# A change to a kernel

A Trainium2 kernel in raw Bass. Each change is traced through the code before it is run; then its result is given, and at the end why.

## The inputs

The reference program's inputs, by name, type and shape:

~~~text
x: float32 [16, 112, 112, 96]
L0_conv_qkv_w: float32 [96, 288]
L0_conv_qkv_b: float32 [288]
L0_conv_proj_w: float32 [96, 96]
L0_conv_proj_b: float32 [96]
L0_conv_rel_bias: float32 [169, 3]
L0_conv_ln1_g: float32 [96]
L0_conv_ln1_b: float32 [96]
L0_conv_ln2_g: float32 [96]
L0_conv_ln2_b: float32 [96]
L0_conv_fc1_w: float32 [96, 384]
L0_conv_fc1_b: float32 [384]
L0_conv_fc2_w: float32 [384, 96]
L0_conv_fc2_b: float32 [96]
L1_conv_dw_kernel: float32 [3, 3, 1, 96]
L1_conv_dw_bias: float32 [96]
L1_conv_pw_kernel: float32 [1, 1, 96, 96]
L1_conv_pw_bias: float32 [96]
L1_conv_gamma: float32 [96]
L1_conv_beta: float32 [96]
L1_conv_moving_mean: float32 [96]
L1_conv_moving_var: float32 [96]
~~~

## The kernel

This version passes the check below. Parts that the changes do not touch are left out, as marked.

~~~python
from contextlib import ExitStack
import numpy as np
import concourse.bass as bass
from concourse import mybir
ALU = mybir.AluOpType
ACT = mybir.ActivationFunctionType
F32 = mybir.dt.float32
AX_X = mybir.AxisListType.X
WS, SHIFT = 7, 3
NT = WS * WS
HW, C, HEADS = 112, 96, 3
HD = C // HEADS
NWIN = HW // WS
TOK = WS * HW
PT_ = WS * NWIN
HALF = TOK // 2
HID = 4 * C
MC = HID // 128
PAIRS = NWIN // 2
PAIR = 64 + NT
SLOTS = HEADS * PAIRS
QUADS = PAIRS // 2
HALVES = ((0, 4), (4, 3))
SCALE = float(HD) ** -0.5
LN_EPS, BN_EPS = 1e-4, 1e-3
MASKED = -100.0
MAP_W = HW + 2
AREA = 10
AREAS = 6
TOP_ROWS, LOW_ROWS = 5, 2
ACT_NORM = HALVES[0][1]
BIAS_LOADS = NT + 1
UNROLL = 4
def swin_conv_kernel(nc, x, qkv_w, qkv_b, proj_w, proj_b, rel_bias_rt, ln1_g, ln1_b, ln2_g, ln2_b,
                     fc1_w, fc1_b, fc2_w, fc2_b, dw_kernel, dw_bias, pw_kernel, pw_bias, gamma, beta,
                     moving_mean, moving_var, eye, rolled_eye, mask, head_blocks, out):
    B = x.shape[0]
    NS = B * NWIN
    x_chunks = x.rearrange("b h (c j) f -> (b h c) (j f)", j=WS)
    out_rows = out.rearrange("b h w f -> (b h) w f")
    def nth(strip, tiles, tile):
        if strip > NS - 1:
            return tiles * NS
        return tiles * strip + tile + 1
    def wait(eng, sem, count):
        if count <= 0:
            return
        eng.wait_ge(sem, count)
    def has(strip):
        return 0 <= strip < NS
    def steps(eng, step, first=-2):
        for t in range(first, NS + 4):
            step(t, t % UNROLL)
    def area_of_strip(s):
        image, k = divmod(s, NWIN)
        if k == 0:
            return (4 + image % 2) * AREA
        return (3 if k == NWIN - 1 else k % 3) * AREA
    def area_below_strip(s):
        image, k = divmod(s, NWIN)
        return area_of_strip(image * NWIN + (k + 1) % NWIN)
    with ExitStack() as ctx:
        def sb(name, *shape):
            return ctx.enter_context(nc.sbuf_tensor(name, list(shape), F32))
        def sem(name):
            return ctx.enter_context(nc.semaphore(name))
        ident = sb("ident", 128, 128)
        roll = sb("roll", PT_, PT_)
        table = sb("table", 128, 2, SLOTS, NT)
        wqkv = sb("wqkv", C, 3 * C)
        wproj = sb("wproj", C + 1, C)
        w1 = sb("w1", C, HID)
        w2 = sb("w2", 128, MC, C)
        wpw = sb("wpw", C + 1, C)
        taps = sb("taps", C, 9)
        cols = sb("cols", C, 8)
        bqkv = sb("bqkv", C, 3)
        bfc1 = sb("bfc1", 128, MC)
        minus_half = sb("minus_half", 128, WS)
        table_load = sb("table_load", 1, 2)
        x_in = sb("x_in", PT_, 4, WS, C)
        xn = sb("xn", PT_, WS, C)
        x1 = sb("x1", PT_, WS, C)
        x1n = sb("x1n", PT_, WS, C)
        o_tile = sb("o_tile", HW, 2, WS, C)
        xT = sb("xT", C, TOK)
        qT = sb("qT", C, TOK)
        kT = sb("kT", C, TOK)
        prob = sb("prob", 128, SLOTS, 64)
        vw = sb("vw", 128, 2, QUADS, 2, C)
        probT = sb("probT", PAIR, HEADS, QUADS, PAIR)
        attnT = sb("attnT", C + 1, NT, NWIN)
        x1T = sb("x1T", C, TOK)
        hT = sb("hT", 128, MC, TOK)
        acc = sb("acc", C + 1, 2, WS, HW)
        ymap = sb("ymap", C, AREAS * AREA, MAP_W)
# ... lines 97 to 103 left out
        bank = [ctx.enter_context(nc.psum_tensor(f"bank{i}", [128, 512], F32)) for i in range(8)]
        const_loaded, rows_loaded = sem("const_loaded"), sem("rows_loaded")
        bias_loaded, row_moved = sem("bias_loaded"), sem("row_moved")
        pool_cleared, dve_set, pe_set, pool_set = sem("pool_cleared"), sem("dve_set"), sem("pe_set"), sem("pool_set")
        dve_cleared, row_step = sem("dve_cleared"), sem("row_step")
        x_loaded = [sem(f"x_loaded{i}") for i in range(4)]
        out_stored = [sem(f"out_stored{i}") for i in range(2)]
        xt_psum, q_psum, k_psum, v_psum = sem("xt_psum"), sem("q_psum"), sem("k_psum"), sem("v_psum")
        s_psum, pt_psum, o_psum, proj_psum = sem("s_psum"), sem("pt_psum"), sem("o_psum"), sem("proj_psum")
        x1t_psum, h_psum, y_psum = sem("x1t_psum"), sem("h_psum"), sem("y_psum")
        pw_psum = sem("pw_psum")
        xt_ready, q_ready, k_copied, exp_done = sem("xt_ready"), sem("q_ready"), sem("k_copied"), sem("exp_done")
        pt_ready, o_ready, x1t_ready = sem("pt_ready"), sem("o_ready"), sem("x1t_ready")
        h_ready, ymap_ready, out_ready = sem("h_ready"), sem("ymap_ready"), sem("out_ready")
        xn_ready, x1n_ready = sem("xn_ready"), sem("x1n_ready")
        s_biased, max_ready, sum_done, rec_ready = sem("s_biased"), sem("max_ready"), sem("sum_done"), sem("rec_ready")
        v_ready, x1_ready = sem("v_ready"), sem("x1_ready")
        stats_done = [sem("stats1_done"), sem("stats2_done")]
        parts_done = [sem("parts1_done"), sem("parts2_done")]
        halves_done = [sem("halves1_done"), sem("halves2_done")]
        ln_ready = [sem("ln1_ready"), sem("ln2_ready")]
        tap_done = sem("tap_done")
# ... lines 126 to 132 left out
        qkv_raw = hT[0:C, 2, C:4 * C]
        proj_row = hT[0:1, 2, 4 * C:5 * C]
        w1_raw = x1T[:, 0:HID]
        rows = x1[0:1].rearrange("p j f -> p (j f)")
# ... lines 137 to 144 left out
        def _(sp):
            const = [
                (ident[:], eye), (roll[:], rolled_eye), (maskt, mask),
                (qkv_raw, qkv_w), (wproj[0:C], proj_w), (w1_raw, fc1_w),
                (w2[:], fc2_w.rearrange("(m p) n -> p m n", p=128)),
                (pw_raw, pw_kernel.rearrange("a b i o -> (a b i) o")),
                (taps[:], dw_kernel),
                (bqkv[:], qkv_b),
                (bfc1[:], fc1_b),
            ] + [(cols[:, i:i + 1], v.rearrange("(f u) -> f u", u=1))
                 for i, v in enumerate((ln1_g, ln1_b, ln2_g, ln2_b, fc2_b, dw_bias, gamma, moving_var))]
            for dst, src in const:
                sp.dma_start(dst, src).then_inc(const_loaded, 16)
            for dst, src in ((proj_b_row, proj_b), (pw_b_row, pw_bias), (beta_row, beta),
                             (mean_row, moving_mean)):
                sp.dma_start(dst, src.rearrange("(u f) -> u f", u=1)).then_inc(rows_loaded, 16)
            def load(t, phase):
                s = t + 3
                if not has(s):
                    return
                slot = (phase + 3) % UNROLL
                wait(sp, x1_ready, nth(t - 1, 2, 1))
                image, k = s // NWIN, s % NWIN
                first = (image * HW + k * WS + SHIFT) * NWIN
                wrapped = (image * HW + (k + 1) % NWIN * WS) * NWIN
                top = (WS - SHIFT) * NWIN
                dst = x_in[:, slot].rearrange("p j f -> p (j f)")
                sp.dma_start(dst[0:top], x_chunks[first:first + top]).then_inc(x_loaded[slot], 16)
                sp.dma_start(dst[top:PT_], x_chunks[wrapped:wrapped + PT_ - top]).then_inc(x_loaded[slot], 16)
            def store(t, phase):
                i = t - 4
                if not has(i):
                    return
                slot = phase % 2
                wait(sp, out_ready, nth(i, 2, 1))
                image, k = i // NWIN, (i + 1) % NWIN
                top = image * HW + k * WS + 2
                low = image * HW + (k + 1) % NWIN * WS
                for row, at, n in ((top, 0, TOP_ROWS), (low, TOP_ROWS, LOW_ROWS)):
                    sp.dma_start(out_rows[row:row + n].rearrange("r w f -> w r f"),
                                 o_tile[:, slot, at:at + n]).then_inc(out_stored[slot], 16)
            def step(t, phase):
                load(t, phase)
                store(t, phase)
            load(-3, 1)
            load(-2, 2)
            sp.wait_ge(dve_set, 6)
            sp.dma_start(wproj[C:C + 1], proj_row).then_inc(row_moved, 16)
            sp.wait_ge(dve_set, 11)
            sp.dma_start(wpw[C:C + 1], pw_row).then_inc(row_moved, 16)
            sp.wait_ge(pool_cleared, 1)
            side = 2 * WS - 1
            for jx in range(WS):
                for ry in range(WS):
                    n = jx * WS + ry
                    src = rel_bias_rt[:, WS - 1 - jx:side - jx, WS - 1 - ry:side - ry]
                    sp.dma_start(bias0[n:n + 1], src).then_inc(bias_loaded, 16)
            sp.wait_ge(bias_loaded, 16 * NT)
            sp.dma_start(bias0[64:64 + NT], bias0[0:NT]).then_inc(bias_loaded, 16)
            sp.wait_ge(dve_cleared, 2)
            steps(sp, step, first=-1)
            stores = [(NS + 1) // 2, NS // 2]
            sp.wait_ge(out_stored[1], 32 * stores[0])
            sp.wait_ge(out_stored[0], 32 * stores[1])
        @block.tensor
        def _(pe):
            pe.wait_ge(dve_cleared, 1)
            pe.wait_ge(const_loaded, 16 * 19)
            pe.wait_ge(rows_loaded, 16 * 4)
            for i in range(3):
                pe.matmul(bank[0][0:C, i:i + 1], qkv_raw[:, i * C:(i + 1) * C], cols[:, 1:2], start=True, stop=True)
            for m in range(MC):
                pe.matmul(bank[1][:, m:m + 1], w1_raw[:, m * 128:(m + 1) * 128], cols[:, 3:4], start=True, stop=True)
            pe.matmul(bank[2][0:1, 0:C], cols[:, 5:6], pw_raw, start=True, stop=True).then_inc(pe_set, 1)
            pe.wait_ge(dve_set, 3)
            pe.matmul(bank[3][0:1, 0:C], bqkv[:, 2:3], wproj[0:C], start=True, stop=True).then_inc(pe_set, 1)
            pe.wait_ge(dve_set, 10)
            pe.matmul(bank[4][0:C, 0:C], ones, bn_diag, start=True, stop=True).then_inc(pe_set, 1)
            pe.wait_ge(dve_set, 12)
            pe.wait_ge(row_moved, 32)
            pe.wait_ge(pool_cleared, 2)
            pe.wait_ge(dve_cleared, 2)
            def scores(t):
                if not has(t):
                    return
                wait(pe, q_ready, nth(t, 2, 1))
                wait(pe, k_copied, nth(t, 2, 1))
                wait(pe, pt_ready, nth(t - 1, 3, 0))
                wait(pe, ymap_ready, nth(t - 2, 2, 0))
                wait(pe, out_ready, nth(t - 5, 2, 1))
                for p in range(PAIRS):
                    for side in range(2):
                        at = slice((2 * p + side) * NT, (2 * p + side + 1) * NT)
                        for h in range(HEADS):
                            hp = slice(h * HD, (h + 1) * HD)
                            mm = pe.matmul(bank[h][64 * side:64 * side + NT, p * NT:(p + 1) * NT],
                                           qT[hp, at], kT[hp, at], start=True, stop=True)
                mm.then_inc(s_psum, 1)
            def queries_keys(t):
                if not has(t + 1):
                    return
                wait(pe, xt_ready, nth(t + 1, 2, 1))
                for u in range(2):
                    pe.matmul(bank[3 + u][0:C, 0:HALF], wqkv[:, 0:C], xT[:, u * HALF:(u + 1) * HALF],
                              start=True, stop=True).then_inc(q_psum, 1)
                for u in range(2):
                    wait(pe, x1_ready, nth(t - 1, 2, u))
                    pe.matmul(bank[5 + u][0:C, 0:HALF], wqkv[:, C:2 * C], xT[:, u * HALF:(u + 1) * HALF],
                              start=True, stop=True).then_inc(k_psum, 1)
            def values(t, i):
                if not has(t + 1):
                    return
                if i == 0:
                    wait(pe, ymap_ready, nth(t - 2, 2, 1))
                else:
                    wait(pe, q_ready, nth(t + 1, 2, 0))
                for q in range(2 * i, 2 * i + 2):
                    for side in range(2):
                        for odd in range(2):
                            w = 4 * q + 2 * odd + side
                            at = (2 * (q % 2) + side) * C
                            mm = pe.matmul(bank[(7, 3)[i]][64 * odd:64 * odd + NT, at:at + C],
                                           xT[:, w * NT:(w + 1) * NT], wqkv[:, 2 * C:], start=True, stop=True)
                mm.then_inc(v_psum, 1)
            def turn_x1(t):
                if not has(t - 1):
                    return
                wait(pe, x1n_rest, nth(t - 1, 1, 0))
                for i, (js, b) in enumerate(((range(4, 7), 0), (range(0, 4), 1))):
                    if i == 1:
                        wait(pe, x1n_ready, nth(t - 1, 1, 0))
                    wait(pe, s_biased, nth(t, 3, i))
                    if not has(t):
                        wait(pe, (pt_ready, ymap_ready)[i], (nth(t - 1, 3, 0), nth(t - 2, 2, 0))[i])
                    for a, j in enumerate(js):
                        mm = pe.transpose(bank[b][0:C, a * PT_:(a + 1) * PT_], x1n[:, j, :], ident[0:PT_, 0:PT_])
                    mm.then_inc(x1t_psum, 1)
            def hidden(t, half):
                if not has(t - 1):
                    return
                for i in range(MC * half, MC * (half + 1)):
                    m = i % MC
                    first, n = ((0, 4), (4, 3))[half]
                    if m == 0:
                        wait(pe, x1t_ready, nth(t - 1, 2, 1 - half))
                    if i < 2:
                        wait(pe, k_copied, nth(t + 1, 2, i))
                    elif i == 2:
                        wait(pe, x1t_ready, nth(t - 1, 2, 0))
                    else:
                        wait(pe, h_ready, nth(t - 1, 6, i - 3))
                    pe.matmul(bank[(5, 6, 0)[m]][:, 0:n * PT_], w1[:, m * 128:(m + 1) * 128],
                              x1T[:, first * PT_:(first + n) * PT_], start=True, stop=True).then_inc(h_psum, 1)
            def second_layer(t, half):
                if not has(t - 1):
# ... lines 300 to 302 left out
                if half == 0:
                    wait(pe, x1t_ready, nth(t - 1, 2, 1))
                    wait(pe, x1_ready, nth(t - 1, 2, 1))
                else:
                    wait(pe, v_ready, nth(t + 1, 2, 0))
# ... lines 308 to 311 left out
                for m in range(MC):
                    wait(pe, h_ready, nth(t - 1, 6, 3 * half + m))
                    mm = pe.matmul(bank[b][0:C, 0:n * PT_], w2[:, m, :], hT[:, m, first * PT_:(first + n) * PT_],
                                   start=False, stop=(m == MC - 1))
                mm.then_inc(y_psum, 1)
            prob_flat = prob[0:PAIR].rearrange("p a m -> p (a m)")
            def turn_probs(t, h):
# ... lines 319 to 323 left out
                else:
                    wait(pe, out_ready, nth(t - 4, 2, 0))
                    wait(pe, q_ready, nth(t + 1, 2, 1))
                for q in range(QUADS):
                    mm = pe.transpose(bank[(0, 3, 4)[h]][0:PAIR, q * PAIR:(q + 1) * PAIR],
                                      prob_flat[:, (h * PAIRS + 2 * q) * 64:][:, 0:PAIR],
                                      ident[0:PAIR, 0:PAIR])
                mm.then_inc(pt_psum, 1)
            def weigh_values(t, phase, h):
                if h == 0:
                    wait(pe, v_ready, nth(t, 2, 1))
                    wait(pe, h_ready, nth(t - 1, 6, 4))
                wait(pe, pt_ready, nth(t, 3, h))
                for q in range(QUADS):
                    for side in range(2):
                        for odd in range(2):
                            rows = slice(64 * odd, 64 * odd + NT)
                            at = (2 * q + side) * NT
                            mm = pe.matmul(bank[5 + odd][h * HD:(h + 1) * HD, at:at + NT],
                                           vw[rows, phase % 2, q, side, h * HD:(h + 1) * HD],
                                           probT[rows, h, q, 64 * side:64 * side + NT], start=True, stop=True)
                if h == HEADS - 1:
                    mm.then_inc(o_psum, 1)
            def turn_x(t):
                if not has(t + 2):
                    return
                wait(pe, xn_ready, nth(t + 2, 1, 0))
                wait(pe, xn_rest, nth(t + 2, 1, 0))
                for i, (js, perm, b) in enumerate(((range(3, 7), ident[0:PT_, 0:PT_], 3), (range(0, 3), roll[:], 4))):
                    wait(pe, pt_ready, nth(t, 3, i + 1))
                    wait(pe, q_ready, nth(t + 1, 2, i))
                    wait(pe, v_ready, nth(t + 1, 2, 1))
                    wait(pe, out_ready, nth(t - 4, 2, 0))
                    for a, j in enumerate(js):
                        mm = pe.transpose(bank[b][0:C, a * PT_:(a + 1) * PT_], xn[:, j, :], perm)
                    mm.then_inc(xt_psum, 1)
            def pointwise(t, phase, i):
                if not has(t - 4):
# ... lines 362 to 365 left out
                if i == 0:
                    wait(pe, tap_done, nth(t - 4, 9, 8))
                    wait(pe, q_ready, nth(t + 1, 2, 1))
                else:
                    wait(pe, s_biased, nth(t, 3, 2))
                for a in range(n):
                    mm = pe.matmul(bank[(4, 2)[i]][0:HW, a * C:(a + 1) * C], acc[:, phase % 2, first + a, :], wpw[:],
                                   start=True, stop=True)
                mm.then_inc(pw_psum, 1)
            def project(t):
                if not has(t):
                    return
                wait(pe, o_ready, nth(t, 1, 0))
                for i, (first, n, b) in enumerate(((0, 4, 5), (4, 3, 6))):
                    for a in range(n):
                        j = first + a
                        col = j - SHIFT if j >= SHIFT else j - SHIFT + WS
                        mm = pe.matmul(bank[b][0:PT_, a * C:(a + 1) * C],
                                       attnT[:, col * WS:(col + 1) * WS, :], wproj[:],
                                       start=True, stop=True)
                    mm.then_inc(proj_psum, 1)
            def step(t, phase):
                scores(t)
                queries_keys(t)
                values(t, 0)
                values(t, 1)
                turn_x1(t)
                pointwise(t, phase, 0)
                hidden(t, 0)
                hidden(t, 1)
                second_layer(t, 0)
                second_layer(t, 1)
                if has(t):
                    for h in range(HEADS):
                        turn_probs(t, h)
                    for h in range(HEADS):
                        weigh_values(t, phase, h)
                turn_x(t)
                pointwise(t, phase, 1)
                project(t)
            steps(pe, step)
        @block.scalar
        def _(act):
            act.wait_ge(dve_set, 12)
            act.wait_ge(pool_cleared, 2)
            act.wait_ge(dve_cleared, 2)
            def exps(t, g):
                if not has(t):
                    return
                wait(act, shifted, nth(t, 3, g))
                p = prob[:, g * PAIRS:(g + 1) * PAIRS, 0:NT]
                act.activation(p, p, ACT.Exp).then_inc(exp_done, 1)
            def queries(t):
                if not has(t + 1):
                    return
                wait(act, s_psum, nth(t, 1, 0))
                for u in range(2):
                    wait(act, q_psum, nth(t + 1, 2, u))
                    act.activation(qT[:, u * HALF:(u + 1) * HALF], bank[3 + u][0:C, 0:HALF], ACT.Identity,
                                   bias=bqkv[:, 0:1], scale=SCALE).then_inc(q_ready, 1)
            def keys(t, u):
                if not has(t + 1):
                    return
                wait(act, s_psum, nth(t, 1, 0))
                wait(act, k_psum, nth(t + 1, 2, u))
                act.activation(kT[:, u * HALF:(u + 1) * HALF], bank[5 + u][0:C, 0:HALF], ACT.Identity,
                               bias=bqkv[:, 1:2]).then_inc(k_copied, 1)
            def outputs(t, phase, i):
                if not has(t - 4):
                    return
                slot = phase % 2
                first, n = HALVES[i]
                if i == 0:
                    wait(act, out_stored[slot], 32 * ((t - 4) // 2))
                wait(act, pw_psum, nth(t - 4, 2, i))
                act.copy(o_tile[:, slot, first:first + n],
                         bank[(4, 2)[i]][0:HW, 0:n * C].rearrange("p (r f) -> p r f", r=n)).then_inc(out_ready, 1)
            def normalise(which, s, dst, src, ready):
                b = ln[which]
                wait(act, scale_ready[which], nth(s, 1, 0))
                for j in range(ACT_NORM):
                    last = act.activation(dst[:, j], src[:, j], ACT.Identity, bias=b["offset"][:, j:j + 1],
                                          scale=b["rstd"][:, j:j + 1])
                last.then_inc(ready, 1)
            def x1_turned(t):
                if not has(t - 1):
                    return
                wait(act, h_psum, nth(t - 2, 6, 5))
                for i, (first, n, b) in enumerate(((4, 3, 0), (0, 4, 1))):
                    wait(act, x1t_psum, nth(t - 1, 2, i))
                    act.copy(x1T[:, first * PT_:(first + n) * PT_], bank[b][0:C, 0:n * PT_]).then_inc(x1t_ready, 1)
            def gelus(t):
                if not has(t - 1):
                    return
                wait(act, y_psum, nth(t - 2, 2, 1))
                for i in range(2 * MC):
                    half, m = i // MC, i % MC
                    first, n = ((0, 4), (4, 3))[half]
                    wait(act, h_psum, nth(t - 1, 6, i))
                    act.activation(hT[:, m, first * PT_:(first + n) * PT_], bank[(5, 6, 0)[m]][:, 0:n * PT_],
                                   ACT.Gelu_apprx_tanh, bias=bfc1[:, m:m + 1]).then_inc(h_ready, 1)
            def probs_turned(t, h):
                if not has(t):
                    return
                wait(act, o_psum, nth(t - 1, 1, 0))
                wait(act, pt_psum, nth(t, 3, h))
                act.copy(probT[:, h].rearrange("p q n -> p (q n)"), bank[(0, 3, 4)[h]][0:PAIR, 0:QUADS * PAIR])\
                    .then_inc(pt_ready, 1)
            def attention_out(t):
                if not has(t):
# ... lines 476 to 489 left out
            def x_turned(t, i):
                if not has(t + 2):
                    return
                first, n, b = ((0, 4, 3), (4, 3, 4))[i]
                wait(act, v_psum, nth(t + 1, 2, 1))
                wait(act, xt_psum, nth(t + 2, 2, i))
                src = bank[b][0:C, 0:n * PT_].rearrange("p (n w) -> p n w", w=NWIN)
                dst = xT[:].rearrange("p (w n) -> p n w", w=NWIN)[:, first * WS:(first + n) * WS, :]
                act.copy(dst, src).then_inc(xt_ready, 1)
            def into_map(t, half):
# ... lines 500 to 513 left out
                for r0, nr, row in parts:
                    dst = ymap[:, row:row + nr, 1:1 + HW].rearrange("p r (c j) -> p j r c", j=WS)
                    last = act.activation(dst[:, first:first + n], src[:, :, r0:r0 + nr, :], ACT.Relu,
                                          bias=cols[:, 4:5])
                last.then_inc(ymap_ready, 1)
            def step(t, phase):
                if has(t - 1):
                    act.activation(table_load[:, 1:2], table_load[:, 0:1], ACT.Gelu_apprx_tanh)
                queries(t)
                keys(t, 0)
                keys(t, 1)
                if has(t - 1):
                    wait(act, x1t_psum, nth(t - 2, 2, 1))
                    normalise(1, t - 1, x1n, x1, x1n_ready)
                x1_turned(t)
                outputs(t, phase, 0)
                gelus(t)
                for g in range(3):
                    exps(t, g)
                if has(t + 2):
                    wait(act, xt_psum, nth(t + 1, 2, 1))
                    normalise(0, t + 2, xn, x_in[:, (phase + 2) % UNROLL], xn_ready)
                into_map(t, 0)
                for h in range(HEADS):
                    probs_turned(t, h)
                into_map(t, 1)
                attention_out(t)
                outputs(t, phase, 1)
                x_turned(t, 0)
                x_turned(t, 1)
            steps(act, step)
        @block.vector
        def _(dve):
            dve.memset(attnT[C:C + 1], 1.0)
            dve.memset(acc[C:C + 1], 1.0)
            dve.memset(ones, 1.0).then_inc(dve_set, 1)
            for b in (0, 1, 2, 3, 7):
                last = dve.memset(bank[b][:], 0.0)
            last.then_inc(dve_cleared, 1)
            dve.memset(ymap[:], 0.0).then_inc(dve_cleared, 1)
            dve.wait_ge(const_loaded, 16 * 19)
            dve.wait_ge(rows_loaded, 16 * 4)
            dve.wait_ge(pe_set, 1)
            dve.tensor_tensor(bfc1[:], bank[1][:, 0:MC], bfc1[:], ALU.add).then_inc(dve_set, 1)
            dve.tensor_tensor(bqkv[:], bank[0][0:C, 0:3], bqkv[:], ALU.add).then_inc(dve_set, 1)
            dve.wait_ge(dve_set, 3)
            dve.tensor_scalar(bqkv[:, 0:1], bqkv[:, 0:1], SCALE, None, ALU.mult).then_inc(dve_set, 1)
            dve.tensor_scalar(wqkv[:], qkv_raw, cols[:, 0:1], None, ALU.mult).then_inc(dve_set, 1)
            dve.wait_ge(pe_set, 2)
            dve.tensor_tensor(proj_row, bank[3][0:1, 0:C], proj_b_row, ALU.add).then_inc(dve_set, 1)
            dve.tensor_scalar(w1[:], w1_raw, cols[:, 2:3], None, ALU.mult).then_inc(dve_set, 1)
            dve.tensor_scalar(var_eps, cols[:, 7:8], BN_EPS, None, ALU.add).then_inc(dve_set, 1)
            dve.wait_ge(pool_set, 1)
            dve.tensor_tensor(bn_factor, inv_std, cols[:, 6:7], ALU.mult).then_inc(dve_set, 1)
            dve.wait_ge(dve_set, 9)
            dve.tensor_scalar(bn_diag, ident[0:C, 0:C], bn_factor, None, ALU.mult).then_inc(dve_set, 1)
            dve.tensor_tensor(row_a, bank[2][0:1, 0:C], pw_b_row, ALU.add).then_inc(row_step, 1)
            dve.wait_ge(row_step, 1)
            dve.tensor_tensor(row_b, row_a, mean_row, ALU.subtract).then_inc(row_step, 1)
            dve.wait_ge(row_step, 2)
            dve.wait_ge(pe_set, 3)
            dve.tensor_tensor(row_a, row_b, bank[4][0:1, 0:C], ALU.mult).then_inc(row_step, 1)
            dve.wait_ge(row_step, 3)
            dve.tensor_tensor(pw_row, row_a, beta_row, ALU.add).then_inc(dve_set, 1)
            dve.tensor_tensor(wpw[0:C], bank[4][0:C, 0:C], pw_raw, ALU.mult).then_inc(dve_set, 1)
            dve.wait_ge(dve_set, 12)
            dve.wait_ge(dve_cleared, 2)
            dve.wait_ge(pool_cleared, 2)
            dve.wait_ge(row_moved, 32)
            def build_table():
                dve.wait_ge(bias_loaded, 16 * BIAS_LOADS)
                slots = table[:].rearrange("p l (h q) m -> p l h q m", h=HEADS)
                for last_strip in range(2):
                    for first, n, last_pair in ((0, PAIRS - 1, 0), (PAIRS - 1, 1, 1)):
                        m = maskt[:, last_strip, last_pair].unsqueeze(1).broadcast_to([128, n, NT])
                        for h in range(HEADS):
                            b = bias0[:, h * NT:(h + 1) * NT].unsqueeze(1).broadcast_to([128, n, NT])
                            last = dve.tensor_tensor(slots[:, last_strip, h, first:first + n], b, m, ALU.add)
                last.then_inc(dve_set, 1)
                dve.wait_ge(dve_set, 13)
            def add_bias(t, phase, g):
                if not has(t):
                    return
                at = slice(g * PAIRS, (g + 1) * PAIRS)
                if g == 0:
                    wait(dve, pt_psum, nth(t - 1, 3, 2))
                wait(dve, s_psum, nth(t, 1, 0))
                bias = table[:, 1 if t % NWIN == NWIN - 1 else 0]
                dve.tensor_tensor(prob[:, at, 0:NT],
                                  bank[g][:, 0:PAIRS * NT].rearrange("p (a m) -> p a m", m=NT),
                                  bias[:, at], ALU.add).then_inc(s_biased, 1)
            def find_max(t, g):
                if not has(t):
                    return
                at = slice(g * PAIRS, (g + 1) * PAIRS)
                wait(dve, s_biased, nth(t, 3, g))
                dve.tensor_reduce(smax[:, at], prob[:, at, 0:NT], AX_X, ALU.max).then_inc(max_ready, 1)
            def add_up(t, g):
                if not has(t):
                    return
                at = slice(g * PAIRS, (g + 1) * PAIRS)
                wait(dve, exp_done, nth(t, 3, g))
                dve.tensor_reduce(ssum[:, at], prob[:, at, 0:NT], AX_X, ALU.add).then_inc(sum_done, 1)
                wait(dve, sum_done, nth(t, 3, g))
                dve.reciprocal(srec[:, at], ssum[:, at]).then_inc(rec_ready, 1)
            def tap(t, phase, i):
                c = t - 3
# ... lines 621 to 631 left out
                for row, at, n in parts:
# ... lines 633 to 636 left out
                    else:
                        last = dve.scalar_tensor_tensor(out=dst, in0=src, scalar=taps[:, i:i + 1], in1=dst,
                                                        op0=ALU.mult, op1=ALU.add)
                last.then_inc(tap_done, 1)
            def values(t, phase, i):
                if not has(t + 1):
                    return
                wait(dve, o_psum, nth(t - 1, 1, 0))
                wait(dve, v_psum, nth(t + 1, 2, i))
                dve.tensor_copy(vw[:, (phase + 1) % 2, 2 * i:2 * i + 2].rearrange("p q s f -> p (q s f)"),
                                bank[(7, 3)[i]][:, 0:4 * C]).then_inc(v_ready, 1)
            def norm_stats(which, s, src, eps):
                b = ln[which]
                for j in range(WS):
                    last = dve.bn_stats(b["stats"][:, j], src[:, j])
                last.then_inc(stats_done[which], 1)
                st = b["stats"]
                wait(dve, stats_done[which], nth(s, 1, 0))
                dve.tensor_tensor(b["sum"][:], st[:, :, 1], st[:, :, 4], ALU.add)
                dve.tensor_tensor(b["diff"][:], st[:, :, 1], st[:, :, 4], ALU.subtract)
                dve.tensor_tensor(b["dev"][:], st[:, :, 2], st[:, :, 5], ALU.add).then_inc(parts_done[which], 1)
                wait(dve, parts_done[which], nth(s, 1, 0))
                dve.tensor_scalar(b["minus_mean"][:], b["sum"][:], -0.5, None, ALU.mult)
# ... lines 660 to 666 left out
            def norm_x(t, phase):
                if not has(t + 2):
                    return
                slot = (phase + 2) % UNROLL
                wait(dve, xn_ready, nth(t + 1, 1, 0))
                wait(dve, xn_rest, nth(t + 1, 1, 0))
                wait(dve, x_loaded[slot], 32 * ((t + 2) // UNROLL + 1))
                norm_stats(0, t + 2, x_in[:, slot], LN_EPS)
            def add_x(t, phase):
# ... lines 676 to 680 left out
                for i, (first, n, b) in enumerate(((0, 4, 5), (4, 3, 6))):
                    wait(dve, proj_psum, nth(t, 2, i))
                    js = slice(first, first + n)
                    dve.tensor_tensor(x1[:, js], bank[b][0:PT_, 0:n * C].rearrange("p (j f) -> p j f", j=n),
                                      x_in[:, phase, js], ALU.add).then_inc(x1_ready, 1)
                wait(dve, x1_ready, nth(t, 2, 1))
                norm_stats(1, t, x1, LN_EPS)
            def step(t, phase):
                for g in range(3):
                    add_bias(t, phase, g)
                for g in range(3):
                    find_max(t, g)
                tap(t, phase, 0)
                tap(t, phase, 1)
                values(t, phase, 0)
                tap(t, phase, 2)
                values(t, phase, 1)
                norm_x(t, phase)
                if t == -1:
                    build_table()
                tap(t, phase, 3)
                for g in range(3):
                    add_up(t, g)
                for i in range(4, 9):
                    tap(t, phase, i)
                add_x(t, phase)
            steps(dve, step)
        @block.gpsimd
        def _(pool):
            pool.memset(bias0, 0.0).then_inc(pool_cleared, 1)
            pool.memset(minus_half[:], -0.5)
            pool.memset(table_load[:], 0.0)
            pool.memset(prob[:], 0.0).then_inc(pool_cleared, 1)
            pool.wait_ge(pool_cleared, 2)
            pool.wait_ge(dve_set, 8)
            pool.tensor_tensor(inv_std, var_eps, minus_half[0:C, 0:1], ALU.pow).then_inc(pool_set, 1)
            def shift(t, g):
                if not has(t):
                    return
                at = slice(g * PAIRS, (g + 1) * PAIRS)
                wait(pool, max_ready, nth(t, 3, g))
                p = prob[:, at, 0:NT]
                m = smax[:, at].unsqueeze(2).broadcast_to([128, PAIRS, NT])
                pool.tensor_tensor(p, p, m, ALU.subtract).then_inc(shifted, 1)
            def divide(t, g):
                if not has(t):
                    return
                at = slice(g * PAIRS, (g + 1) * PAIRS)
                wait(pool, rec_ready, nth(t, 3, g))
                p = prob[:, at, 0:NT]
                r = srec[:, at].unsqueeze(2).broadcast_to([128, PAIRS, NT])
                pool.tensor_tensor(p, p, r, ALU.mult).then_inc(p_ready, 1)
            def root(which, s):
                b = ln[which]
                wait(pool, ln_ready[which], nth(s, 1, 0))
                pool.tensor_tensor(b["rstd"][:], b["var_eps"][:], minus_half[0:PT_], ALU.pow)\
                    .then_inc(rstd_done[which], 1)
                wait(pool, rstd_done[which], nth(s, 1, 0))
                pool.tensor_tensor(b["offset"][:], b["minus_mean"][:], b["rstd"][:], ALU.mult)\
                    .then_inc(scale_ready[which], 1)
            def rest(which, dst, src, done):
                b = ln[which]
                for j in range(ACT_NORM, WS):
                    last = pool.tensor_scalar(dst[:, j], src[:, j], b["minus_mean"][:, j:j + 1],
                                              b["rstd"][:, j:j + 1], ALU.add, ALU.mult)
                last.then_inc(done, 1)
            def step(t, phase):
                if has(t - 1):
                    root(1, t - 1)
                    wait(pool, x1t_psum, nth(t - 2, 2, 1))
                    rest(1, x1n, x1, x1n_rest)
                for g in range(3):
                    shift(t, g)
                if has(t + 2):
                    root(0, t + 2)
                for g in range(3):
                    divide(t, g)
                if has(t + 2):
                    wait(pool, xt_psum, nth(t + 1, 2, 1))
                    rest(0, xn, x_in[:, (phase + 2) % UNROLL], xn_rest)
            steps(pool, step)
_F = "float32"
_BLOCK = "L0_conv_"
_CONV = "L1_conv_"
_INS = ([_BLOCK + n for n in ("qkv_w", "qkv_b", "proj_w", "proj_b", "rel_bias", "ln1_g", "ln1_b", "ln2_g", "ln2_b",
# ... lines 766 to 774 left out
    col, row = np.arange(NT) // WS, np.arange(NT) % WS
# ... lines 776 to 779 left out
    for last_strip in range(2):
        for last_pair in range(2):
# ... lines 782 to 786 left out
    first, second = slice(0, NT), slice(64, 64 + NT)
# ... lines 788 to 792 left out
def kernel(**inputs):
# ... lines 794 to 797 left out
    def give(name, a):
        a = np.ascontiguousarray(a)
        arrays[name] = a
        args.append(nc.dram_tensor(name, a.shape, mybir.dt.from_np(a.dtype), kind="ExternalInput").ap())
# ... lines 802 to 817 left out
    args.append(nc.dram_tensor("out_0", shape, F32, kind="ExternalOutput").ap())
# ... lines 819 to 822 left out
~~~

## The check

Each version is built for the chip and then run in the instruction-level simulator with its race detector on. The run must end, and the outputs must be finite and agree with the reference within bounds. A version can fail by a data race, a semaphore race, a deadlock, NaN or inf, wrong values, a read of memory that it has not written, or a refusal by the build. The simulator fills memory that was never written with NaN and refuses most reads of bytes that still belong to an earlier tile.

## Change 1, to the kernel above

~~~diff
--- before.py
+++ after.py
@@ -22,6 +22,10 @@
 QUADS = PAIRS // 2
 HALVES = ((0, 4), (4, 3))
 SCALE = float(HD) ** -0.5
+PACKED = ((("q", 1), ("q", 2), ("q", 0), ("k", 0)), (("q", 0), ("k", 0), ("q", 1), ("q", 2)))
+HEAD_OF = ((1, 0), (2, 2), (0, 1))
+ROWS_OF = ((0, 0), (1, 3), (2, 2))
+APART = 2
 LN_EPS, BN_EPS = 1e-4, 1e-3
 MASKED = -100.0
 MAP_W = HW + 2
@@ -67,14 +71,17 @@
         ident = sb("ident", 128, 128)
         roll = sb("roll", PT_, PT_)
         table = sb("table", 128, 2, SLOTS, NT)
-        wqkv = sb("wqkv", C, 3 * C)
+        wqk = sb("wqk", C, 2, 128)
+        wk12 = sb("wk12", C, 2 * HD)
+        wv = sb("wv", C, C)
         wproj = sb("wproj", C + 1, C)
         w1 = sb("w1", C, HID)
         w2 = sb("w2", 128, MC, C)
         wpw = sb("wpw", C + 1, C)
         taps = sb("taps", C, 9)
         cols = sb("cols", C, 8)
-        bqkv = sb("bqkv", C, 3)
+        bqkv = sb("bqkv", 128, 4)
+        bqkv_raw = sb("bqkv_raw", 128, 4, 3)
         bfc1 = sb("bfc1", 128, MC)
         minus_half = sb("minus_half", 128, WS)
         table_load = sb("table_load", 1, 2)
@@ -84,8 +91,9 @@
         x1n = sb("x1n", PT_, WS, C)
         o_tile = sb("o_tile", HW, 2, WS, C)
         xT = sb("xT", C, TOK)
-        qT = sb("qT", C, TOK)
-        kT = sb("kT", C, TOK)
+        qk = sb("qk", 128, TOK)
+        k12 = sb("k12", 128, HALF)
+        k0 = sb("k0", C, HALF)
         prob = sb("prob", 128, SLOTS, 64)
         vw = sb("vw", 128, 2, QUADS, 2, C)
         probT = sb("probT", PAIR, HEADS, QUADS, PAIR)
@@ -113,6 +121,7 @@
         x1t_psum, h_psum, y_psum = sem("x1t_psum"), sem("h_psum"), sem("y_psum")
         pw_psum = sem("pw_psum")
         xt_ready, q_ready, k_copied, exp_done = sem("xt_ready"), sem("q_ready"), sem("k_copied"), sem("exp_done")
+        k0_moved = sem("k0_moved")
         pt_ready, o_ready, x1t_ready = sem("pt_ready"), sem("o_ready"), sem("x1t_ready")
         h_ready, ymap_ready, out_ready = sem("h_ready"), sem("ymap_ready"), sem("out_ready")
         xn_ready, x1n_ready = sem("xn_ready"), sem("x1n_ready")
@@ -149,10 +158,14 @@
                 (w2[:], fc2_w.rearrange("(m p) n -> p m n", p=128)),
                 (pw_raw, pw_kernel.rearrange("a b i o -> (a b i) o")),
                 (taps[:], dw_kernel),
-                (bqkv[:], qkv_b),
+                (bqkv_raw[0:C, 3], qkv_b),
                 (bfc1[:], fc1_b),
             ] + [(cols[:, i:i + 1], v.rearrange("(f u) -> f u", u=1))
                  for i, v in enumerate((ln1_g, ln1_b, ln2_g, ln2_b, fc2_b, dw_bias, gamma, moving_var))]
+            for u in range(2):
+                for g, (kind, h) in enumerate(PACKED[u]):
+                    const.append((bqkv_raw[g * HD:(g + 1) * HD, u], qkv_b[h * HD:(h + 1) * HD]))
+                const.append((bqkv_raw[64 * u:64 * u + 64, 2], qkv_b[HD:C]))
             for dst, src in const:
                 sp.dma_start(dst, src).then_inc(const_loaded, 16)
             for dst, src in ((proj_b_row, proj_b), (pw_b_row, pw_bias), (beta_row, beta),
@@ -183,8 +196,15 @@
                 for row, at, n in ((top, 0, TOP_ROWS), (low, TOP_ROWS, LOW_ROWS)):
                     sp.dma_start(out_rows[row:row + n].rearrange("r w f -> w r f"),
                                  o_tile[:, slot, at:at + n]).then_inc(out_stored[slot], 16)
+            def move_keys(t):
+                if not has(t + 1):
+                    return
+                for u, (a, b) in enumerate(((96, 64), (32, 0))):
+                    wait(sp, q_ready, nth(t + 1, 2, u))
+                    sp.dma_start(k0[b:b + HD, :], qk[a:a + HD, u * HALF:(u + 1) * HALF]).then_inc(k0_moved, 16)
             def step(t, phase):
                 load(t, phase)
+                move_keys(t)
                 store(t, phase)
             load(-3, 1)
             load(-2, 2)
@@ -209,15 +229,21 @@
         @block.tensor
         def _(pe):
             pe.wait_ge(dve_cleared, 1)
-            pe.wait_ge(const_loaded, 16 * 19)
+            pe.wait_ge(const_loaded, 16 * 29)
             pe.wait_ge(rows_loaded, 16 * 4)
-            for i in range(3):
-                pe.matmul(bank[0][0:C, i:i + 1], qkv_raw[:, i * C:(i + 1) * C], cols[:, 1:2], start=True, stop=True)
+            for u in range(2):
+                for g, (kind, h) in enumerate(PACKED[u]):
+                    at = (0 if kind == "q" else C) + h * HD
+                    pe.matmul(bank[0][g * HD:(g + 1) * HD, u:u + 1], qkv_raw[:, at:at + HD], cols[:, 1:2],
+                              start=True, stop=True)
+                pe.matmul(bank[0][64 * u:64 * u + 64, 2:3], qkv_raw[:, C + HD:2 * C], cols[:, 1:2],
+                          start=True, stop=True)
+            pe.matmul(bank[0][0:C, 3:4], qkv_raw[:, 2 * C:], cols[:, 1:2], start=True, stop=True)
             for m in range(MC):
                 pe.matmul(bank[1][:, m:m + 1], w1_raw[:, m * 128:(m + 1) * 128], cols[:, 3:4], start=True, stop=True)
             pe.matmul(bank[2][0:1, 0:C], cols[:, 5:6], pw_raw, start=True, stop=True).then_inc(pe_set, 1)
             pe.wait_ge(dve_set, 3)
-            pe.matmul(bank[3][0:1, 0:C], bqkv[:, 2:3], wproj[0:C], start=True, stop=True).then_inc(pe_set, 1)
+            pe.matmul(bank[3][0:1, 0:C], bqkv[0:C, 3:4], wproj[0:C], start=True, stop=True).then_inc(pe_set, 1)
             pe.wait_ge(dve_set, 10)
             pe.matmul(bank[4][0:C, 0:C], ones, bn_diag, start=True, stop=True).then_inc(pe_set, 1)
             pe.wait_ge(dve_set, 12)
@@ -228,29 +254,47 @@
                 if not has(t):
                     return
                 wait(pe, q_ready, nth(t, 2, 1))
-                wait(pe, k_copied, nth(t, 2, 1))
+                wait(pe, k_copied, nth(t, 1, 0))
+                wait(pe, k0_moved, 32 * (t + 1))
                 wait(pe, pt_ready, nth(t - 1, 3, 0))
                 wait(pe, ymap_ready, nth(t - 2, 2, 0))
                 wait(pe, out_ready, nth(t - 5, 2, 1))
-                for p in range(PAIRS):
-                    for side in range(2):
-                        at = slice((2 * p + side) * NT, (2 * p + side + 1) * NT)
-                        for h in range(HEADS):
-                            hp = slice(h * HD, (h + 1) * HD)
-                            mm = pe.matmul(bank[h][64 * side:64 * side + NT, p * NT:(p + 1) * NT],
-                                           qT[hp, at], kT[hp, at], start=True, stop=True)
+                def score(g, w):
+                    u = w // PAIRS
+                    r = ROWS_OF[g][u]
+                    rows = slice(r * HD, (r + 1) * HD)
+                    at = slice(w % PAIRS * NT, (w % PAIRS + 1) * NT)
+                    side, p = w % 2, w // 2
+                    return pe.matmul(bank[g][64 * side:64 * side + NT, p * NT:(p + 1) * NT],
+                                     qk[rows, w * NT:(w + 1) * NT], (k0 if HEAD_OF[g][u] == 0 else k12)[rows, at],
+                                     start=True, stop=True)
+                for w in range(APART):
+                    score(1, w)
+                for w in range(PAIRS):
+                    score(0, w)
+                    score(2, w)
+                    if w + APART < PAIRS:
+                        score(1, w + APART)
+                for w in range(PAIRS, NWIN):
+                    score(0, w)
+                    score(2, w)
+                    if w - APART >= PAIRS:
+                        score(1, w - APART)
+                for w in range(NWIN - APART, NWIN):
+                    mm = score(1, w)
                 mm.then_inc(s_psum, 1)
             def queries_keys(t):
                 if not has(t + 1):
                     return
                 wait(pe, xt_ready, nth(t + 1, 2, 1))
                 for u in range(2):
-                    pe.matmul(bank[3 + u][0:C, 0:HALF], wqkv[:, 0:C], xT[:, u * HALF:(u + 1) * HALF],
+                    pe.matmul(bank[3 + u][:, 0:HALF], wqk[:, u, :], xT[:, u * HALF:(u + 1) * HALF],
                               start=True, stop=True).then_inc(q_psum, 1)
+                wait(pe, x1_ready, nth(t - 1, 2, 0))
                 for u in range(2):
-                    wait(pe, x1_ready, nth(t - 1, 2, u))
-                    pe.matmul(bank[5 + u][0:C, 0:HALF], wqkv[:, C:2 * C], xT[:, u * HALF:(u + 1) * HALF],
-                              start=True, stop=True).then_inc(k_psum, 1)
+                    mm = pe.matmul(bank[5][64 * u:64 * u + 64, 0:HALF], wk12[:], xT[:, u * HALF:(u + 1) * HALF],
+                                   start=True, stop=True)
+                mm.then_inc(k_psum, 1)
             def values(t, i):
                 if not has(t + 1):
                     return
@@ -264,7 +308,7 @@
                             w = 4 * q + 2 * odd + side
                             at = (2 * (q % 2) + side) * C
                             mm = pe.matmul(bank[(7, 3)[i]][64 * odd:64 * odd + NT, at:at + C],
-                                           xT[:, w * NT:(w + 1) * NT], wqkv[:, 2 * C:], start=True, stop=True)
+                                           xT[:, w * NT:(w + 1) * NT], wv[:], start=True, stop=True)
                 mm.then_inc(v_psum, 1)
             def turn_x1(t):
                 if not has(t - 1):
@@ -287,8 +331,10 @@
                     first, n = ((0, 4), (4, 3))[half]
                     if m == 0:
                         wait(pe, x1t_ready, nth(t - 1, 2, 1 - half))
-                    if i < 2:
-                        wait(pe, k_copied, nth(t + 1, 2, i))
+                    if i == 0:
+                        wait(pe, k_copied, nth(t + 1, 1, 0))
+                    elif i == 1:
+                        wait(pe, x1_ready, nth(t - 1, 2, 1))
                     elif i == 2:
                         wait(pe, x1t_ready, nth(t - 1, 2, 0))
                     else:
@@ -329,20 +375,21 @@
                                       prob_flat[:, (h * PAIRS + 2 * q) * 64:][:, 0:PAIR],
                                       ident[0:PAIR, 0:PAIR])
                 mm.then_inc(pt_psum, 1)
-            def weigh_values(t, phase, h):
-                if h == 0:
+            def weigh_values(t, phase, g):
+                if g == 0:
                     wait(pe, v_ready, nth(t, 2, 1))
                     wait(pe, h_ready, nth(t - 1, 6, 4))
-                wait(pe, pt_ready, nth(t, 3, h))
+                wait(pe, pt_ready, nth(t, 3, g))
                 for q in range(QUADS):
                     for side in range(2):
                         for odd in range(2):
                             rows = slice(64 * odd, 64 * odd + NT)
                             at = (2 * q + side) * NT
+                            h = HEAD_OF[g][q // 2]
                             mm = pe.matmul(bank[5 + odd][h * HD:(h + 1) * HD, at:at + NT],
                                            vw[rows, phase % 2, q, side, h * HD:(h + 1) * HD],
-                                           probT[rows, h, q, 64 * side:64 * side + NT], start=True, stop=True)
-                if h == HEADS - 1:
+                                           probT[rows, g, q, 64 * side:64 * side + NT], start=True, stop=True)
+                if g == HEADS - 1:
                     mm.then_inc(o_psum, 1)
             def turn_x(t):
                 if not has(t + 2):
@@ -421,15 +468,14 @@
                 wait(act, s_psum, nth(t, 1, 0))
                 for u in range(2):
                     wait(act, q_psum, nth(t + 1, 2, u))
-                    act.activation(qT[:, u * HALF:(u + 1) * HALF], bank[3 + u][0:C, 0:HALF], ACT.Identity,
-                                   bias=bqkv[:, 0:1], scale=SCALE).then_inc(q_ready, 1)
-            def keys(t, u):
+                    act.activation(qk[:, u * HALF:(u + 1) * HALF], bank[3 + u][:, 0:HALF], ACT.Identity,
+                                   bias=bqkv[:, u:u + 1]).then_inc(q_ready, 1)
+            def keys(t):
                 if not has(t + 1):
                     return
                 wait(act, s_psum, nth(t, 1, 0))
-                wait(act, k_psum, nth(t + 1, 2, u))
-                act.activation(kT[:, u * HALF:(u + 1) * HALF], bank[5 + u][0:C, 0:HALF], ACT.Identity,
-                               bias=bqkv[:, 1:2]).then_inc(k_copied, 1)
+                wait(act, k_psum, nth(t + 1, 1, 0))
+                act.activation(k12[:], bank[5][:, 0:HALF], ACT.Identity, bias=bqkv[:, 2:3]).then_inc(k_copied, 1)
             def outputs(t, phase, i):
                 if not has(t - 4):
                     return
@@ -520,8 +566,7 @@
                 if has(t - 1):
                     act.activation(table_load[:, 1:2], table_load[:, 0:1], ACT.Gelu_apprx_tanh)
                 queries(t)
-                keys(t, 0)
-                keys(t, 1)
+                keys(t)
                 if has(t - 1):
                     wait(act, x1t_psum, nth(t - 2, 2, 1))
                     normalise(1, t - 1, x1n, x1, x1n_ready)
@@ -551,14 +596,30 @@
                 last = dve.memset(bank[b][:], 0.0)
             last.then_inc(dve_cleared, 1)
             dve.memset(ymap[:], 0.0).then_inc(dve_cleared, 1)
-            dve.wait_ge(const_loaded, 16 * 19)
+            dve.wait_ge(const_loaded, 16 * 29)
             dve.wait_ge(rows_loaded, 16 * 4)
             dve.wait_ge(pe_set, 1)
             dve.tensor_tensor(bfc1[:], bank[1][:, 0:MC], bfc1[:], ALU.add).then_inc(dve_set, 1)
-            dve.tensor_tensor(bqkv[:], bank[0][0:C, 0:3], bqkv[:], ALU.add).then_inc(dve_set, 1)
+            for u in range(2):
+                for g, (kind, h) in enumerate(PACKED[u]):
+                    r, i = slice(g * HD, (g + 1) * HD), 0 if kind == "q" else 1
+                    dve.tensor_tensor(bqkv[r, u:u + 1], bank[0][r, u:u + 1], bqkv_raw[r, u, i:i + 1], ALU.add)
+            dve.tensor_tensor(bqkv[:, 2:3], bank[0][:, 2:3], bqkv_raw[:, 2, 1:2], ALU.add)
+            dve.tensor_tensor(bqkv[0:C, 3:4], bank[0][0:C, 3:4], bqkv_raw[0:C, 3, 2:3], ALU.add).then_inc(dve_set, 1)
             dve.wait_ge(dve_set, 3)
-            dve.tensor_scalar(bqkv[:, 0:1], bqkv[:, 0:1], SCALE, None, ALU.mult).then_inc(dve_set, 1)
-            dve.tensor_scalar(wqkv[:], qkv_raw, cols[:, 0:1], None, ALU.mult).then_inc(dve_set, 1)
+            dve.tensor_scalar(bqkv[0:C, 0:1], bqkv[0:C, 0:1], SCALE, None, ALU.mult)
+            dve.tensor_scalar(bqkv[0:HD, 1:2], bqkv[0:HD, 1:2], SCALE, None, ALU.mult)
+            dve.tensor_scalar(bqkv[64:128, 1:2], bqkv[64:128, 1:2], SCALE, None, ALU.mult).then_inc(dve_set, 1)
+            for u in range(2):
+                for g, (kind, h) in enumerate(PACKED[u]):
+                    to = wqk[:, u, g * HD:(g + 1) * HD]
+                    at = (0 if kind == "q" else C) + h * HD
+                    if kind == "q":
+                        dve.tensor_scalar(to, qkv_raw[:, at:at + HD], cols[:, 0:1], SCALE, ALU.mult, ALU.mult)
+                    else:
+                        dve.tensor_scalar(to, qkv_raw[:, at:at + HD], cols[:, 0:1], None, ALU.mult)
+            dve.tensor_scalar(wk12[:], qkv_raw[:, C + HD:2 * C], cols[:, 0:1], None, ALU.mult)
+            dve.tensor_scalar(wv[:], qkv_raw[:, 2 * C:], cols[:, 0:1], None, ALU.mult).then_inc(dve_set, 1)
             dve.wait_ge(pe_set, 2)
             dve.tensor_tensor(proj_row, bank[3][0:1, 0:C], proj_b_row, ALU.add).then_inc(dve_set, 1)
             dve.tensor_scalar(w1[:], w1_raw, cols[:, 2:3], None, ALU.mult).then_inc(dve_set, 1)
@@ -584,11 +645,13 @@
                 dve.wait_ge(bias_loaded, 16 * BIAS_LOADS)
                 slots = table[:].rearrange("p l (h q) m -> p l h q m", h=HEADS)
                 for last_strip in range(2):
-                    for first, n, last_pair in ((0, PAIRS - 1, 0), (PAIRS - 1, 1, 1)):
+                    for first, n, u, last_pair in ((0, PAIRS // 2, 0, 0), (PAIRS // 2, PAIRS // 2 - 1, 1, 0),
+                                                   (PAIRS - 1, 1, 1, 1)):
                         m = maskt[:, last_strip, last_pair].unsqueeze(1).broadcast_to([128, n, NT])
-                        for h in range(HEADS):
+                        for g in range(3):
+                            h = HEAD_OF[g][u]
                             b = bias0[:, h * NT:(h + 1) * NT].unsqueeze(1).broadcast_to([128, n, NT])
-                            last = dve.tensor_tensor(slots[:, last_strip, h, first:first + n], b, m, ALU.add)
+                            last = dve.tensor_tensor(slots[:, last_strip, g, first:first + n], b, m, ALU.add)
                 last.then_inc(dve_set, 1)
                 dve.wait_ge(dve_set, 13)
             def add_bias(t, phase, g):
~~~

### Trace

1. Hunks in order.
   - Constants: PACKED, HEAD_OF, ROWS_OF, APART.
   - SBUF: wqkv becomes wqk, wk12, wv; bqkv grows to [128,4]; bqkv_raw is new; qT and kT become qk, k12, k0. Semaphore k0_moved is new.
   - SP: ten more const loads; move_keys copies qk into k0.
   - PE: bias matmuls into bank 0; waits of 16*29; new scores order; queries to banks 3 and 4 with 128 rows; both key matmuls in bank 5; wv; waits in hidden; head index in weigh_values.
   - ACT: queries without scale, a single keys copy.
   - DVE: bias adds, scaling, weight packing, table build.

2. Const count. The old list has 11 + 8 = 19 entries. Each u adds 4 + 1, so 29 in all, as both waits say. bqkv_raw slots 0 and 1 get rows 0..127 in four blocks, slot 2 gets rows 0..63 and 64..127, slot 3 rows 0..95. Reads: `bqkv_raw[r, u, i:i + 1]`, `[:, 2, 1:2]`, `[0:C, 3, 2:3]`. All loaded. bqkv[96:128, 3] is never written, but the only reader takes `bqkv[0:C, 3:4]`.

3. Bias matmuls: outputs [32,1] at partitions 0, 32, 64, 96 of bank 0, columns 0 and 1; [64,1] at 0 and 64, column 2; [96,1] in column 3. Each is a complete group, so a `start=True` that clears a neighbour's bits loses no sum; the Trainium skill's PSUM page says only bits are cleared, not data. Tile positions 0/32/64/96 are legal by the TensorE page.

4. dve_set numbering: ones 1, bfc1 2, the last bqkv add 3, the last scaling 4, wv 5, proj_row 6. SP waits 6 and 11, PE 3, 10, 12: unchanged. The scalings sit behind `dve.wait_ge(dve_set, 3)`, attached to the last of the adds on the in-order queue. Each add has one PSUM and one SBUF input, from the same start quadrant.

5. Is the scaling right? PACKED[0] has q in rows 0..95: `bqkv[0:C, 0:1]` scaled. PACKED[1] has q in 0..31 and 64..127: both scaled, k0 at 32..63 left alone. The q columns of wqk get gamma and SCALE, k columns gamma only, so ACT without scale yields the old q and unscaled k.

6. Head mapping. g=0: u=0 row block 0, head 1, qk rows hold q1 and k12 rows 0..31 hold k1 of half 0. u=1 row block 0, head 0: q0, and k0[0:32]. g=1: u=0 block 1: q2, k12[32:64] is k2. u=1 block 3: q2, k12[96:128] is k2 of half 1. g=2: u=0 block 2: q0 and k0[64:96]; u=1 block 2: q1 and k12[64:96] is k1. The moves are 96→64 for half 0 and 32→0 for half 1, the k0 blocks. HALF = 392 = 8*49, so `w % PAIRS` indexes correctly. k0[32:64] is never read.

7. Table: pairs 0..3 with u=0, 4..6 with u=1, 7 with u=1 and last_pair. That is windows 0..7, 8..13, 14..15. weigh_values takes `HEAD_OF[g][q // 2]`; q=0,1 are windows 0..7. Head outputs: g0 writes h1 for q0-1, h0 for q2-3; g1 h2 for all; g2 h0 then h1. Every block is written once.

8. Can move_keys overwrite k0 under scores? It waits q_ready of strip t+1; ACT did that copy after `wait(act, s_psum, nth(t, 1, 0))`, which is on the last score matmul. For strip 0 no reader exists. Are both copies landed before scores? `32 * (t + 1)`: strip 0 needs 32, strip 1 needs 64, strip NS-1 needs 32*NS. Copies of the next strip cannot start before s_psum of this one, so no later increment fills the count.

9. Can ACT overwrite qk while the DMA reads it? The next queries wait on s_psum of that strip, raised after PE passed k0_moved. Closed through the chain.

10. Deadlock? SP step t: load(t) needs x1_ready(t-1), move_keys(t) needs q_ready(t+1) from early ACT step t, store(t) needs outputs(t). scores(t+1) needs only move_keys(t), behind store(t-1), a product of step t-1. At start, steps from -1 give move_keys(-1), strip 0, whose xT comes from step -2 with x loaded by load(-3). norm_x(t) takes strip t+2 loaded in SP step t-1, behind move_keys(t-2). No cycle.

11. Banks 5 and 6. The key matmuls wait x1_ready(t-1,2,0), meaning 2t-1, after DVE read bank 5. k_psum and k_copied now count one per strip, and every wait uses nth(.,1,0). hidden i=0 (bank 5) waits k_copied; i=1 (bank 6) waits x1_ready(t-1,2,1) = 2t, the last reader of bank 6. At t=0 hidden is skipped; weigh_values on bank 5 waits pt_ready(0), which ACT raises after keys(0) in its FIFO. At the end nth caps at NS, equal to the k_copied total.

12. Banks 3 and 4 now use partitions 96..127 too. Earlier users reaching there are probabilities (113 rows), values in bank 3, pointwise in bank 4. turn_x waits pt_ready, v_ready and out_ready(t-4,2,0) before its transposes, and queries follow it and xt_ready. ACT reads 128 written rows. Bank 5 is likewise fully written, 64 + 64 rows.

13. Row tiles sharing a bank. Banks 0 and 2 keep row blocks 0 and 2. Bank 1 takes row block 1 for w 0..7, then block 3 for w 8..15. The PSUM page warns that concurrent writes from different row tiles into one bank collide. Order: score(1,7) comes at loop w=5; then w=6,7,8,9 each issue scores 0 and 2, then score(0,10), score(2,10), then score(1,8). Ten matmuls lie between. Five of them share row block 0 and serialise there, so score(1,8) starts only after four whole streams on that block following score(1,7). Matmuls also start and end in program order. The gap covers the overlap window, though it rests on timing rather than a semaphore.

14. Space: added 1024+256+384+16+48+3136+1568+1568 = 8000 bytes, removed 1152+12+6272 = 7436; growth 564 bytes, with visible tensors near 120 KiB. Lines of add_x, attention_out, turn_probs and second_layer are partly left out; nothing printed contradicts them.

15. Weighing. Values, counts and buffer reuse all close. The riskiest new access is bank 1 written from row blocks 1 and 3; the APART order around `if w - APART >= PAIRS` keeps them apart. The next is the k0 copy, closed by `wait(pe, k0_moved, 32 * (t + 1))`. The forecast is a pass, with a bank conflict as the remaining doubt.

Verdict before the run: it passes the check (chance of passing: 82 in 100).

### Result

The version failed with a data race.

~~~text
PsumBankConflict: PSUM bank conflict (core 0): PE WRITE(bank1) and the earlier PE WRITE(bank1) both use PSUM bank 1, partitions 0-31, and nothing orders them: the earlier instruction is PE instruction #68 and engine PE is only synchronized with PE instructions through #44. PSUM collision: two Tensor Engine matmuls from different row tiles (stationary operands at SBUF partitions 32 and 96, tiling mode 32x64) write the same PSUM bank quadrant (partitions 0-48 and 0-48) without ordering. The PE array runs different row tiles of one tiling mode concurrently; on trn2 this is NRT error 1004 (PSUM_COLLISION) at 4 or more fp32 columns per matmul and silently wrong sums at 1-2 columns.
Prior Instruction I-2791 :  PE Matmult out=[dt.float32@bank1_set+147:[[512, 49], [1, 49]]] in=[dt.float32@k12_set+12838:[[392, 32], [1, 49]], dt.float32@qk_set+25382:[[784, 32], [1, 49]]] start_tensor_calc=True stop_tensor_calc=True tile_size=(32, 64) tile_position=(32, 0) 
Current Instruction I-2805 :  PE Matmult out=[dt.float32@bank1_set+196:[[512, 49], [1, 49]]] in=[dt.float32@k12_set+37632:[[392, 32], [1, 49]], dt.float32@qk_set+75656:[[784, 32], [1, 49]]] start_tensor_calc=True stop_tensor_calc=True tile_size=(32, 64) tile_position=(96, 0) 
~~~

## Trying a fix

Step 13 found these writes but trusted timing: bank 1, w=6 (column 147) from tile (32, 0), w=8 (196) from (96, 0), both partitions 0-48. PE is synchronized only through #44, short of #68. Completion of score(1,7) must be awaited; other score banks keep one row block.

~~~diff
--- before.py
+++ after.py
@@ -123,4 +123,5 @@
         xt_ready, q_ready, k_copied, exp_done = sem("xt_ready"), sem("q_ready"), sem("k_copied"), sem("exp_done")
         k0_moved = sem("k0_moved")
+        block_done = sem("block_done")
         pt_ready, o_ready, x1t_ready = sem("pt_ready"), sem("o_ready"), sem("x1t_ready")
         h_ready, ymap_ready, out_ready = sem("h_ready"), sem("ymap_ready"), sem("out_ready")
@@ -275,9 +276,13 @@
                     score(2, w)
                     if w + APART < PAIRS:
-                        score(1, w + APART)
+                        mm = score(1, w + APART)
+                        if w + APART == PAIRS - 1:
+                            mm.then_inc(block_done, 1)
                 for w in range(PAIRS, NWIN):
                     score(0, w)
                     score(2, w)
                     if w - APART >= PAIRS:
+                        if w - APART == PAIRS:
+                            wait(pe, block_done, nth(t, 1, 0))
                         score(1, w - APART)
                 for w in range(NWIN - APART, NWIN):
~~~

score(1,7) raises block_done once per strip, and PE waits for t + 1 before score(1,8), so all block 1 writes are complete first. The producer precedes the wait, and the next strip's increment follows it, so neither deadlock nor an uncounted early increment arises. The next strip returns to block 1 only after pt_ready, which follows s_psum. One semaphore is added and no buffer. A fault hidden behind this one, perhaps near left-out lines, is the remaining risk. Chance of passing: 87 in 100.

The patched version passed the check.

The run confirms that `block_done` orders the two halves of bank 1 for the check; the patched version was not run on a chip. The patch cures the fault, because `score(1, 8)` now depends on the completion of `score(1, 7)`. It adds one wait per strip and gives up any overlap across that one switch. The packed heads and the `APART` order stay. The printed code shows no other place to mend.

## Why change 1 failed

The rule that decides the case is in the Trainium skill's PSUM page and in the message: different row tiles may not access one PSUM bank at the same time, and software must synchronise them. Distance in the queue is no such synchronisation. Before the change each head kept one row block and one bank, `qT[hp, at]` into `bank[h]`.

A chip that overlapped the two writes would raise `PSUM_COLLISION` (error 1004), since each matmul here has 49 fp32 columns. Whether the ten matmuls between `score(1, 7)` and `score(1, 8)` always prevent overlap is not settled.

The trace in hindsight. Step 13 went wrong. It named the exact hazard, then closed it with "The gap covers the overlap window, though it rests on timing rather than a semaphore." `APART = 2` and the interleaved loops set only the issue order, and no wait on PE stands between the two halves. In-order start and end does not prevent overlap, since the TensorE page has matmuls of different row tiles running concurrently, with starts about 4 ns apart.

The claim of four whole streams on row block 0 was also unchecked. `side = w % 2` sends windows 6, 8 and 10 to output partition 0 and windows 7 and 9 to partition 64, so these are different column tiles and need not serialise. The count of ten matmuls was right.

Step 15 ranked this as the riskiest access but called the `if w - APART >= PAIRS` order its closure. The patched version keeps that order and puts a wait inside it. No second fault showed.

To carry over. When a change lets matmuls of one tiling mode with different stationary start partitions (row tiles) write the same PSUM bank and quadrant, look for a semaphore wait or an explicit drain between them that covers the completion of the old row tile's last matmul there; matmuls issued in between are not an ordering.
